# Three-layer compressed interaction network over gathered embeddings, followed by an MLP

A Trainium2 kernel in raw Bass, and a series of changes to it. Each change is traced through the code, then its result is given.

The batch of 1024 is worked in eight tiles of 128 rows, and each tile in two halves of eight embedding dimensions, so that pair `p` is `2 * it + h`. `gpsimd` gathers embedding rows, the tensor engine transposes them, the scalar engine copies them to `x0_t`, and `sync` stages them in DRAM and reloads them as `x0_rot`, `x0_shift` and the broadcast blocks of `x0_wide`. Layer 0 multiplies shifted fields and adds a square term; layers 1 and 2 form 16 product steps each on `vector` and `gpsimd` in `dve_ring` and `pool_ring`, which the tensor engine contracts into `acc`. The scalar engine applies Relu, `vector` sums over the dimensions into `features`, and the MLP runs after the last tile in the space of `x0_wide`. Every order between engines comes from counting semaphores such as `l0_made`, `layer_done` and `x0_loaded`.

## The inputs

The reference program's inputs, by name, type and shape:

~~~text
dense_ctx: float32 [1024, 16]
ids: int32 [1024, 32]
tbl_0: float32 [12500, 16]
tbl_1: float32 [125000, 16]
tbl_2: float32 [12500, 16]
tbl_3: float32 [12500, 16]
tbl_4: float32 [1000, 16]
tbl_5: float32 [1250, 16]
tbl_6: float32 [1250, 16]
tbl_7: float32 [1250, 16]
tbl_8: float32 [125000, 16]
tbl_9: float32 [1250, 16]
tbl_10: float32 [1250, 16]
tbl_11: float32 [1250, 16]
tbl_12: float32 [1000, 16]
tbl_13: float32 [1000, 16]
tbl_14: float32 [12500, 16]
tbl_15: float32 [1000, 16]
tbl_16: float32 [1000, 16]
tbl_17: float32 [125000, 16]
tbl_18: float32 [1000, 16]
tbl_19: float32 [1000, 16]
tbl_20: float32 [12500, 16]
tbl_21: float32 [12500, 16]
tbl_22: float32 [1250, 16]
tbl_23: float32 [1250, 16]
tbl_24: float32 [1000, 16]
tbl_25: float32 [12500, 16]
tbl_26: float32 [125000, 16]
tbl_27: float32 [12500, 16]
tbl_28: float32 [12500, 16]
tbl_29: float32 [1000, 16]
tbl_30: float32 [1000, 16]
tbl_31: float32 [125000, 16]
W_top1: float32 [208, 512]
b_top1: float32 [512]
W_top2: float32 [512, 256]
b_top2: float32 [256]
W_top3: float32 [256, 1]
L0_rec_W0: float32 [32, 32, 64]
L0_rec_W1: float32 [32, 64, 64]
L0_rec_W2: float32 [32, 64, 64]
~~~

## The kernel

This version passes the check below.

~~~python
from contextlib import ExitStack
import concourse.bass as bass
from concourse import mybir
F32 = mybir.dt.float32
I32 = mybir.dt.int32
ALU = mybir.AluOpType
ACT = mybir.ActivationFunctionType
AX_X = mybir.AxisListType.X
P = 128
BATCH = 1024
FIELDS = 32
DIM = 16
HK = 64
LAYERS = 3
TILES = BATCH // P
PAIRS = 2 * TILES
D_CHUNK = 4
CHUNK = D_CHUNK * P
WIDE = 2 * CHUNK
ROWS = FIELDS * DIM
STEPS = FIELDS // 2
Q = P // FIELDS
SHIFT_TILES = 4
WRAP = Q * SHIFT_TILES
ROW_TILES = ROWS // P
POOL_STEPS = {(0, 1): (4, 9, 14), (0, 2): (5, 10, 14), (1, 1): (4, 9, 14), (1, 2): (3, 6, 9, 12, 15)}
POOL_STEPS_FIRST = {(0, 1): (), (0, 2): (), (1, 1): (7, 15), (1, 2): (5, 11)}
PHASES = tuple(POOL_STEPS)
DVE_RING, POOL_RING = 5, 2
GATHERED_AFTER = {(0, 1): (4, 4, 4), (0, 2): (2, 3, 3), (1, 1): (4, 4, 4), (1, 2): (0, 0, 0, 0, 0)}
L0_EARLY = {10: (0,), 12: (1,)}
L0_LATE = (2, 3)
BLOCK = 4
FIRST_STEP = {1: 0, 2: 2 * BLOCK}
H1, H2 = 512, 256
HALF = 512
REST = HK + DIM
MLP_LOADS = 16 * 6
def pool_steps(it, h, layer):
    first = isinstance(it, int) and it == 0
    return (POOL_STEPS_FIRST if first else POOL_STEPS)[h, layer]
def dve_steps(it, h, layer):
    return tuple(t for t in range(STEPS) if t not in pool_steps(it, h, layer))
def in_tile(steps, it, h, layer):
    return sum(len(steps(it, *phase)) for phase in PHASES[:PHASES.index((h, layer))])
def made_before(steps, it, h, layer):
    whole = [sum(len(steps(i, *phase)) for phase in PHASES) for i in (0, 1)]
    if isinstance(it, int) and it == 0:
        return in_tile(steps, it, h, layer)
    return whole[1] * (it - 1) + (whole[0] + in_tile(steps, it, h, layer))
assert sum(map(sum, GATHERED_AFTER.values())) == FIELDS
for _ring, _steps in ((DVE_RING, dve_steps), (POOL_RING, pool_steps)):
    assert all(sum(len(_steps(i, *phase)) for phase in PHASES) % _ring == 0 for i in (0, 1))
def cin_tower(nc, dense_ctx, ids, tables, w_top1, b_top1, w_top2, b_top2, w_top3,
              w0_ab, w0_ba, w0_diag, w1, w2, ident, out):
    with ExitStack() as ctx:
        def sb(name, shape, dt=F32):
            return ctx.enter_context(nc.sbuf_tensor(name, shape, dt))
        def psum(name, shape):
            return ctx.enter_context(nc.psum_tensor(name, shape, F32))
        def sem(name):
            return ctx.enter_context(nc.semaphore(name))
        x0_rows = nc.dram_tensor("x0_rows", (TILES * (FIELDS + WRAP), DIM * P), F32, kind="Internal").ap()
        x0_wide = sb("x0_wide", [P, 6, BLOCK * WIDE])
        dve_ring = sb("dve_ring", [P, DVE_RING, WIDE])
        pool_ring = sb("pool_ring", [P, POOL_RING, WIDE])
        l0_ring = sb("l0_ring", [P, SHIFT_TILES, WIDE])
        gathered = sb("gathered", [P, ROWS])
        x0_t = sb("x0_t", [P, ROW_TILES, P])
        x0_rot = sb("x0_rot", [P, WIDE])
        x0_shift = sb("x0_shift", [P, SHIFT_TILES, WIDE])
        squares = sb("squares", [FIELDS, WIDE])
        x_sb = [sb(f"x_sb{l}", [P, WIDE]) for l in range(2)]
        layer_out = sb("layer_out", [P, LAYERS, 2, CHUNK])
        z_half = sb("z_half", [P, P])
        z_low = sb("z_low", [HK, P])
        features = sb("features", [P, 2, BATCH])
        w0_sb = sb("w0_sb", [P, SHIFT_TILES, HK])
        w0d_sb = sb("w0d_sb", [FIELDS, HK])
        w_sb = [sb(f"w_sb{l}", [P, STEPS, HK]) for l in (1, 2)]
        ident_sb = sb("ident_sb", [P, P])
        idx = sb("idx", [P, TILES, FIELDS], I32)
        acc = [psum(f"acc{i}", [P, CHUNK]) for i in range(2)]
        x_ps = [psum(f"x_ps{l}", [P, WIDE]) for l in range(2)]
        x0_rot_ps = psum("x0_rot_ps", [P, WIDE])
        gathered1 = pool_ring[:, 0, 0:ROWS]
        w0b_sb = pool_ring[:, 1, 0:SHIFT_TILES * HK].rearrange("p (t k) -> p t k", k=HK)
        dense = pool_ring[:, 1, CHUNK:CHUNK + TILES * DIM].rearrange("p (t f) -> p t f", f=DIM)
        free0 = x0_wide[:, 0:2, :].rearrange("p a n -> p (a n)")
        free1 = x0_wide[:, 2:4, :].rearrange("p a n -> p (a n)")
        taken = [0]
        def mlp(n, rows=P):
            taken[0] += n
            return free0[0:rows, taken[0] - n:taken[0]]
        wt1 = mlp(2 * H1).rearrange("p (c j) -> p c j", c=2)
        wt2 = mlp(H1 // P * H2).rearrange("p (c j) -> p c j", j=H2)
        wt3 = mlp(H2 // P)
        b1 = mlp(H1 // P)
        b2 = mlp(H2 // P)
        y_sb = mlp(BATCH, 1)
        h1 = free1[:, 0:H1 // P * BATCH].rearrange("p (c n) -> p c n", n=BATCH)
        h2 = free1[:, H1 // P * BATCH:(H1 + H2) // P * BATCH].rearrange("p (c n) -> p c n", n=BATCH)
        weights = sem("weights")
        weights_b = sem("weights_b")
        w0_added = sem("w0_added")
        idx_loaded = sem("idx_loaded")
        idx_moved = sem("idx_moved")
        first_gathered = [sem(f"first_gathered{j}") for j in range(ROW_TILES)]
        tile1_gathered = sem("tile1_gathered")
        rows_gathered = sem("rows_gathered")
        turned_made = sem("turned_made")
        x0_t_made = sem("x0_t_made")
        x0_staged = sem("x0_staged")
        rot_loaded = sem("rot_loaded")
        shift_loaded = sem("shift_loaded")
        rot_ps_made = sem("rot_ps_made")
        squares_made = sem("squares_made")
        x0_loaded = [sem(f"x0_loaded{i}") for i in range(6)]
        l0_made = sem("l0_made")
        l0_used = sem("l0_used")
        dve_made = sem("dve_made")
        dve_used = sem("dve_used")
        pool_made = sem("pool_made")
        pool_used = sem("pool_used")
        layer_done = [sem(f"layer_done{l}") for l in range(LAYERS)]
        x_ps_made = [sem(f"x_ps_made{l}") for l in range(2)]
        x_sb_made = [sem(f"x_sb_made{l}") for l in range(2)]
        layer_out_made = sem("layer_out_made")
        z_half_made = sem("z_half_made")
        z_low_made = sem("z_low_made")
        z_made = sem("z_made")
        dense_loaded = sem("dense_loaded")
        mlp_loaded = sem("mlp_loaded")
        dense_turned = sem("dense_turned")
        dense_made = sem("dense_made")
        mlp_done = sem("mlp_done")
        h1_made = sem("h1_made")
        h2_made = sem("h2_made")
        y_made = sem("y_made")
        y_written = sem("y_written")
        def out_count(layer, p):
            if layer == 0:
                return 1 if isinstance(p, int) and p == 0 else 3 * p
            if isinstance(p, int) and p == PAIRS - 1:
                return 3 * p + (2 if layer == 1 else 3)
            return 3 * p + (2 if layer == 1 else 4)
        def block_slot(h, block):
            return 2 * h + block if block < 2 else 2 + block
        def block_loads(it, h, block):
            return 32 * (it + 1) if block < 2 else 32 * (2 * it + h + 1)
        def staged(tile):
            first = 16 * (ROW_TILES + WRAP * DIM // P)
            return first + 32 * tile
        def rows_of(tile):
            return x0_rows[bass.ts(tile, FIELDS + WRAP), :]
        def turned(j):
            first = j % 2 * CHUNK + j // 2 * P
            return x0_rot_ps[:, first:first + P]
        def step_at(layer, t):
            return (FIRST_STEP[layer] + t) % STEPS
        def x0_step(h, layer, t):
            t = step_at(layer, t)
            return x0_wide[:, block_slot(h, t // BLOCK), (t % BLOCK) * WIDE:(t % BLOCK + 1) * WIDE]
        def iterations(eng, body):
            body(0)
            with eng.Fori(1, TILES - 2) as it:
                body(it)
            body(TILES - 2)
            body(TILES - 1)
        def there(it, ahead):
            return not isinstance(it, int) or it + ahead < TILES
        block = ctx.enter_context(nc.Block())
        @block.sync
        def _(sp):
            def stage(tile, parts):
                rows = rows_of(tile).rearrange("f (d b) -> (f d) b", b=P).rearrange("(j p) b -> p j b", p=P)
                for first, src in ((0, parts), (ROW_TILES, [j for j in parts if j < WRAP * DIM // P])):
                    if src:
                        dst = rows[:, first + src[0]:first + src[-1] + 1, :]
                        sp.dma_start(dst, x0_t[:, src[0]:src[-1] + 1, :]).then_inc(x0_staged, 16)
            def load_block(tile, h, blk):
                slot = block_slot(h, blk)
                rows = rows_of(tile)[2 * BLOCK * blk:2 * BLOCK * (blk + 1), h * WIDE:(h + 1) * WIDE]
                rows = rows.rearrange("(t a) n -> a t n", a=2)
                for a in range(2):
                    dst = x0_wide[a * HK:(a + 1) * HK, slot, :].rearrange("p (t n) -> p t n", n=WIDE)
                    src = rows[a].unsqueeze(0).broadcast_to([HK, BLOCK, WIDE])
                    sp.dma_start(dst, src).then_inc(x0_loaded[slot], 16)
            def load_rot(tile, h):
                for q in range(Q):
                    rows = rows_of(tile)[q:q + FIELDS, h * WIDE:(h + 1) * WIDE]
                    sp.dma_start(x0_rot[q * FIELDS:(q + 1) * FIELDS, :], rows).then_inc(rot_loaded, 16)
            def load_shift(tile, h):
                for q in range(Q):
                    rows = rows_of(tile)[Q:, h * WIDE:(h + 1) * WIDE]
                    row = rows.ap[0][0]
                    src = bass.AP(rows.tensor, rows.offset, [[row, FIELDS], [Q * row, SHIFT_TILES], list(rows.ap[1])])
                    sp.dma_start(x0_shift[q * FIELDS:(q + 1) * FIELDS, :, :], src).then_inc(shift_loaded, 16)
            def block_read(it, h, blk):
                last = (BLOCK * blk - FIRST_STEP[2]) % STEPS + BLOCK
                def through(steps):
                    return made_before(steps, it, h, 2) + sum(t < last for t in steps(it, h, 2))
                sp.wait_ge(dve_made, through(dve_steps))
                sp.nop(nofuse=True)
                if not isinstance(it, int) or through(pool_steps) > 0:
                    sp.wait_ge(pool_made, through(pool_steps))
            def load_operands(tile, h, p):
                if h == 0:
                    sp.wait_ge(x0_staged, staged(tile))
                    sp.nop(nofuse=True)
                sp.wait_ge(squares_made, p + 2)
                sp.nop(nofuse=True)
                load_rot(tile, h)
                sp.wait_ge(l0_made, SHIFT_TILES * (p + 2))
                sp.nop(nofuse=True)
                load_shift(tile, h)
            sp.dma_start(idx[:], ids.rearrange("(t p) f -> p t f", p=P)).then_inc(idx_loaded, 16)
            sp.dma_start(dense, dense_ctx.rearrange("(t p) f -> p t f", p=P)).then_inc(dense_loaded, 16)
            sp.dma_start(ident_sb[:], ident).then_inc(weights, 16)
            sp.dma_start(w0_sb[:], w0_ab).then_inc(weights, 16)
            sp.dma_start(w0d_sb[:], w0_diag).then_inc(weights, 16)
            sp.dma_start(w_sb[0][:], w1.rearrange("m h k -> (m h) k").rearrange("(t p) k -> p t k", p=P)).then_inc(weights, 16)
            sp.dma_start(w_sb[1][:], w2.rearrange("m h k -> (m h) k").rearrange("(t p) k -> p t k", p=P)).then_inc(weights, 16)
            sp.dma_start(w0b_sb[:], w0_ba).then_inc(weights_b, 16)
            for j in range(ROW_TILES):
                sp.wait_ge(x0_t_made, j + 1)
                stage(0, [j])
                sp.wait_ge(x0_staged, 16 * (j + 1 + min(j + 1, WRAP * DIM // P)))
                if j < ROW_TILES - 1:
                    load_block(0, 0, j)
            load_rot(0, 0)
            load_shift(0, 0)
            load_block(0, 0, ROW_TILES - 1)
            sp.wait_ge(squares_made, 1)
            load_rot(0, 1)
            sp.wait_ge(l0_made, SHIFT_TILES)
            load_shift(0, 1)
            load_block(0, 1, 0)
            load_block(0, 1, 1)
            def body(it):
                for h in range(2):
                    p = 2 * it + h
                    start = h == 0 and isinstance(it, int) and it == 0
                    if not start and there(it, 1):
                        load_operands(it + 1, h, p)
                    for blk in (2, 3):
                        if h == 0 or there(it, 1):
                            block_read(it, h, blk)
                            load_block(it + h, 1 - h, blk)
                        if blk == 2 and (start or h == 1 and there(it, 2)):
                            sp.wait_ge(x0_t_made, ROW_TILES + it + h + 1)
                            stage(it + h + 1, list(range(ROW_TILES)))
                    if start:
                        load_operands(it + 1, h, p)
                    if there(it, 1):
                        for blk in (0, 1):
                            block_read(it, h, blk)
                            load_block(it + 1, h, blk)
            iterations(sp, body)
            block_read(TILES - 1, 0, 1)
            sp.dma_start(wt1[:, 0, :], w_top1[0:P, :]).then_inc(mlp_loaded, 16)
            sp.dma_start(wt1[0:REST, 1, :], w_top1[P:, :]).then_inc(mlp_loaded, 16)
            sp.dma_start(wt2, w_top2.rearrange("(c p) j -> p c j", p=P)).then_inc(mlp_loaded, 16)
            sp.dma_start(wt3, w_top3).then_inc(mlp_loaded, 16)
            sp.dma_start(b1, b_top1).then_inc(mlp_loaded, 16)
            sp.dma_start(b2, b_top2).then_inc(mlp_loaded, 16)
            sp.wait_ge(y_made, BATCH // HALF)
            sp.dma_start(out.rearrange("n a -> a n"), y_sb).then_inc(y_written, 16)
            sp.wait_ge(y_written, 16)
        @block.gpsimd
        def _(pool):
            def gather(slot, fields, into=gathered):
                for f in fields:
                    pool.indirect_dma_start(
                        into[:, f * DIM:(f + 1) * DIM], None, tables[f],
                        bass.IndirectOffsetOnAxis(ap=idx[:, slot, f:f + 1], axis=0)).then_inc(
                            (first_gathered[f * DIM // P], tile1_gathered, rows_gathered)[slot], 16)
            def phase(it, h, layer):
                p = 2 * it + h
                first = isinstance(it, int) and it == 0
                field = sum(sum(GATHERED_AFTER[phase]) for phase in PHASES[:PHASES.index((h, layer))])
                for i, t in enumerate(pool_steps(it, h, layer)):
                    n = made_before(pool_steps, it, h, layer) + i
                    if i == 0:
                        pool.wait_ge(x_sb_made[layer - 1], 4 * p + 4)
                    if first and i == 0:
                        pool.wait_ge(turned_made, 2 * ROW_TILES)
                    if layer == 1:
                        pool.wait_ge(x0_loaded[block_slot(h, t // BLOCK)], block_loads(it, h, t // BLOCK))
                    if not isinstance(n, int) or n >= POOL_RING:
                        pool.wait_ge(pool_used, n - POOL_RING + 1)
                    slot = (in_tile(pool_steps, it, h, layer) + i) % POOL_RING
                    nc.gpsimd.tensor_tensor(pool_ring[:, slot, :], x0_step(h, layer, t), x_sb[layer - 1][:],
                                            ALU.mult).then_inc(pool_made, 1)
                    if not first and there(it, 2):
                        if field == 0:
                            pool.wait_ge(rows_gathered, 16 * FIELDS * it)
                            nc.gpsimd.tensor_copy(idx[:, 2:3, :], idx[:, bass.ds(it + 2, 1), :]).then_inc(idx_moved, 1)
                            pool.wait_ge(idx_moved, it)
                            pool.wait_ge(turned_made, ROW_TILES * (it + 2))
                            pool.nop(nofuse=True)
                        gather(2, range(field, field + GATHERED_AFTER[h, layer][i]))
                        field += GATHERED_AFTER[h, layer][i]
            pool.wait_ge(idx_loaded, 16)
            gather(0, range(FIELDS))
            pool.wait_ge(w0_added, Q)
            gather(1, range(FIELDS), into=gathered1)
            pool.wait_ge(turned_made, ROW_TILES)
            gather(2, range(FIELDS))
            def body(it):
                for h, layer in PHASES:
                    phase(it, h, layer)
            iterations(pool, body)
        @block.scalar
        def _(act):
            def take_turned(tile):
                act.wait_ge(turned_made, ROW_TILES * (tile + 1))
                act.wait_ge(x0_staged, staged(tile - 1))
                rows = x0_rot_ps[:].rearrange("p (k s b) -> p s k b", k=2, b=P)[:, 0:ROW_TILES // 2]
                nc.scalar.copy(x0_t[:].rearrange("p (s k) b -> p s k b", k=2), rows).then_inc(x0_t_made, 1)
            def take_x0(p):
                act.wait_ge(rot_loaded, 16 * Q * (p + 1))
                if not isinstance(p, int) or p > 0:
                    act.wait_ge(l0_made, SHIFT_TILES * p)
                    act.wait_ge(layer_done[0], p)
                nc.scalar.copy(x0_rot_ps[:], x0_rot[:]).then_inc(rot_ps_made, 1)
                nc.scalar.activation(squares[:], x0_rot[0:FIELDS, :], ACT.Square).then_inc(squares_made, 1)
            def finish(layer, p, h, tile):
                a = acc[h]
                act.wait_ge(layer_done[layer], p + 1)
                if layer < 2:
                    for c in range(2):
                        for half in range(2):
                            nc.scalar.activation(x_ps[layer][half * HK:(half + 1) * HK, c * CHUNK:(c + 1) * CHUNK],
                                                 a[c * HK:(c + 1) * HK, :], ACT.Relu).then_inc(x_ps_made[layer], 1)
                if not isinstance(tile, int) or tile > 0:
                    act.wait_ge(z_half_made, LAYERS * (tile - 1) + (layer + 1))
                nc.scalar.activation(layer_out[:, layer, h, :], a[:], ACT.Relu).then_inc(layer_out_made, 1)
                if layer < 2:
                    act.wait_ge(layer_out_made, out_count(layer, p))
                    for c in range(2):
                        for half in range(2):
                            nc.scalar.copy(x_sb[layer][half * HK:(half + 1) * HK, c * CHUNK:(c + 1) * CHUNK],
                                           layer_out[c * HK:(c + 1) * HK, layer, h, :]).then_inc(x_sb_made[layer], 1)
            def lower(layer, tile):
                act.wait_ge(z_half_made, LAYERS * tile + (layer + 1))
                if not isinstance(tile, int) or tile + layer > 0:
                    act.wait_ge(z_made, LAYERS * tile + layer)
                nc.scalar.copy(z_low[:], z_half[HK:P, :]).then_inc(z_low_made, 1)
            act.wait_ge(dense_turned, 1)
            for c in range(2):
                nc.scalar.copy(features[HK:REST, 1, c * CHUNK:(c + 1) * CHUNK],
                               x0_rot_ps[0:DIM, c * CHUNK:(c + 1) * CHUNK]).then_inc(dense_made, 1)
            for j in range(ROW_TILES):
                act.wait_ge(turned_made, j + 1)
                nc.scalar.copy(x0_t[:, j, :], turned(j)).then_inc(x0_t_made, 1)
            take_x0(0)
            finish(0, 0, 0, 0)
            def body(it):
                for h in range(2):
                    p = 2 * it + h
                    if h == 0 or there(it, 1):
                        take_x0(p + 1)
                    finish(1, p, h, it)
                    if h == 1:
                        lower(0, it)
                    elif not (isinstance(it, int) and it == 0):
                        lower(2, it - 1)
                    if h == 0:
                        finish(0, p + 1, 1, it)
                    elif there(it, 1):
                        finish(0, p + 1, 0, it + 1)
                    if h == 1 and there(it, 2) or h == 0 and isinstance(it, int) and it == 0:
                        take_turned(it + h + 1)
                    if h == 1:
                        lower(1, it)
                    finish(2, p, h, it)
            iterations(act, body)
            lower(2, TILES - 1)
            done = 0
            for width, bias, dst, made in ((H1, b1, h1, h1_made), (H2, b2, h2, h2_made)):
                for n in range(BATCH // HALF):
                    for j in range(width // P):
                        bank = x_ps[done % 4 // 2][:, done % 2 * CHUNK:(done % 2 + 1) * CHUNK]
                        done += 1
                        act.wait_ge(mlp_done, done)
                        nc.scalar.activation(dst[:, j, n * HALF:(n + 1) * HALF], bank, ACT.Relu,
                                             bias=bias[:, j:j + 1]).then_inc(made, 1)
            for n in range(BATCH // HALF):
                done += 1
                act.wait_ge(mlp_done, done)
                nc.scalar.copy(y_sb[:, n * HALF:(n + 1) * HALF], acc[n][32 * n:32 * n + 1, :]).then_inc(y_made, 1)
        @block.vector
        def _(dve):
            def products(it, h, layer, between):
                p = 2 * it + h
                steps = dve_steps(it, h, layer)
                for i, t in enumerate(steps):
                    n = made_before(dve_steps, it, h, layer) + i
                    if i == 0:
                        dve.wait_ge(x_ps_made[layer - 1], 4 * p + 4)
                    if layer == 1 and (i == 0 or t // BLOCK > steps[i - 1] // BLOCK):
                        dve.wait_ge(x0_loaded[block_slot(h, t // BLOCK)], block_loads(it, h, t // BLOCK))
                    if not isinstance(n, int) or n >= DVE_RING:
                        dve.wait_ge(dve_used, n - DVE_RING + 1)
                    slot = (in_tile(dve_steps, it, h, layer) + i) % DVE_RING
                    nc.vector.tensor_tensor(dve_ring[:, slot, :], x0_step(h, layer, t), x_ps[layer - 1][:],
                                            ALU.mult).then_inc(dve_made, 1)
                    if i + 1 in between:
                        between[i + 1]()
            def sum_over_d(layer, tile):
                dve.wait_ge(layer_out_made, out_count(layer, 2 * tile + 1))
                if not isinstance(tile, int) or tile + layer > 0:
                    dve.wait_ge(z_low_made, LAYERS * tile + layer)
                    dve.wait_ge(z_made, LAYERS * tile + layer)
                nc.vector.tensor_reduce(z_half[:],
                                        layer_out[:, layer].rearrange("p h (d b) -> p b (h d)", b=P),
                                        AX_X, ALU.add).then_inc(z_half_made, 1)
            def join_chunks(layer, tile):
                rows = slice(HK, P) if layer == 1 else slice(0, HK)
                dve.wait_ge(z_low_made, LAYERS * tile + (layer + 1))
                nc.vector.tensor_tensor(features[rows, layer // 2, bass.ts(tile, P)], z_half[0:HK, :],
                                        z_low[:], ALU.add).then_inc(z_made, 1)
            def l0_products(p, tiles):
                for t in tiles:
                    if t == 0:
                        dve.wait_ge(rot_ps_made, p + 1)
                        dve.wait_ge(shift_loaded, 16 * Q * (p + 1))
                    if not isinstance(p, int) or p > 0:
                        dve.wait_ge(l0_used, SHIFT_TILES * (p - 1) + (t + 1))
                    nc.vector.tensor_tensor(l0_ring[:, t, :], x0_shift[:, t, :], x0_rot_ps[:],
                                            ALU.mult).then_inc(l0_made, 1)
            dve.wait_ge(weights, 80)
            dve.wait_ge(weights_b, 16)
            nc.vector.tensor_tensor(w0_sb[:, 0:SHIFT_TILES - 1, :], w0_sb[:, 0:SHIFT_TILES - 1, :],
                                    w0b_sb[:, 0:SHIFT_TILES - 1, :], ALU.add).then_inc(w0_added, 1)
            for q in range(1, Q):
                rows = slice(q * FIELDS, (q + 1) * FIELDS)
                nc.vector.tensor_tensor(w0_sb[rows, SHIFT_TILES - 1, :], w0_sb[rows, SHIFT_TILES - 1, :],
                                        w0b_sb[rows, SHIFT_TILES - 1, :], ALU.add).then_inc(w0_added, 1)
            l0_products(0, range(SHIFT_TILES))
            def body(it):
                first = isinstance(it, int) and it == 0
                for h in range(2):
                    p = 2 * it + h
                    ahead = h == 0 or there(it, 1)
                    products(it, h, 1, {i: lambda tiles=tiles: l0_products(p + 1, tiles)
                                        for i, tiles in L0_EARLY.items()} if ahead else {})
                    if h == 1:
                        sum_over_d(0, it)
                    elif not first:
                        sum_over_d(2, it - 1)
                    if ahead:
                        l0_products(p + 1, L0_LATE)
                    if h == 1:
                        products(it, h, 2, {3: lambda: join_chunks(0, it), 6: lambda: sum_over_d(1, it),
                                            10: lambda: join_chunks(1, it)})
                    else:
                        products(it, h, 2, {} if first else {3: lambda: join_chunks(2, it - 1)})
            iterations(dve, body)
            sum_over_d(2, TILES - 1)
            join_chunks(2, TILES - 1)
        @block.tensor
        def _(pe):
            def turn(j, rows=gathered):
                nc.tensor.transpose(turned(j), rows[:, j * P:(j + 1) * P],
                                    ident_sb[:]).then_inc(turned_made, 1)
            def turn_tile(tile, p):
                start = isinstance(tile, int) and tile == 1
                pe.wait_ge(tile1_gathered if start else rows_gathered, 16 * FIELDS * (1 if start else tile - 1))
                pe.wait_ge(l0_made, SHIFT_TILES * (p + 2))
                for j in range(ROW_TILES):
                    turn(j, gathered1 if start else gathered)
            def layer0(p, h):
                if not isinstance(p, int) or p > 1:
                    pe.wait_ge(layer_out_made, 3 * p - 2)
                for t in range(SHIFT_TILES):
                    pe.wait_ge(l0_made, SHIFT_TILES * p + t + 1)
                    for c in range(2):
                        last = nc.tensor.matmul(acc[h][c * HK:(c + 1) * HK, :], w0_sb[:, t, :],
                                                l0_ring[:, t, c * CHUNK:(c + 1) * CHUNK], start=(t == 0), stop=False)
                    last.then_inc(l0_used, 1)
                pe.wait_ge(squares_made, p + 1)
                for c in range(2):
                    last = nc.tensor.matmul(acc[h][c * HK:(c + 1) * HK, :], w0d_sb[:],
                                            squares[:, c * CHUNK:(c + 1) * CHUNK], start=False, stop=True)
                last.then_inc(layer_done[0], 1)
            def contract(it, h, layer, between):
                p = 2 * it + h
                pe.wait_ge(layer_out_made, out_count(layer - 1, p))
                i_dve = i_pool = 0
                for t in range(STEPS):
                    if t in pool_steps(it, h, layer):
                        pe.wait_ge(pool_made, made_before(pool_steps, it, h, layer) + i_pool + 1)
                        tile = pool_ring[:, (in_tile(pool_steps, it, h, layer) + i_pool) % POOL_RING, :]
                        used = pool_used
                        i_pool += 1
                    else:
                        pe.wait_ge(dve_made, made_before(dve_steps, it, h, layer) + i_dve + 1)
                        tile = dve_ring[:, (in_tile(dve_steps, it, h, layer) + i_dve) % DVE_RING, :]
                        used = dve_used
                        i_dve += 1
                    for c in range(2):
                        last = nc.tensor.matmul(acc[h][c * HK:(c + 1) * HK, :], w_sb[layer - 1][:, step_at(layer, t), :],
                                                tile[:, c * CHUNK:(c + 1) * CHUNK],
                                                start=(t == 0), stop=(t == STEPS - 1))
                    last.then_inc(used, 1)
                    if t == STEPS - 1:
                        n = (i_pool if used is pool_used else i_dve)
                        steps = pool_steps if used is pool_used else dve_steps
                        pe.wait_ge(used, made_before(steps, it, h, layer) + n)
                        pe.sem_inc(layer_done[layer], 1)
                    if t in between:
                        between[t]()
            pe.wait_ge(dense_loaded, 16)
            pe.wait_ge(weights, 80)
            for t in range(TILES):
                last = nc.tensor.matmul(x0_rot_ps[0:DIM, t * P:(t + 1) * P],
                                        dense[:, t, :], ident_sb[:], start=True, stop=True)
            last.then_inc(dense_turned, 1)
            pe.wait_ge(dense_made, 2)
            for j in range(ROW_TILES):
                pe.wait_ge(first_gathered[j], 16 * FIELDS // ROW_TILES)
                if j >= 2:
                    pe.wait_ge(x0_t_made, j - 1)
                turn(j)
            pe.wait_ge(w0_added, Q)
            layer0(0, 0)
            def body(it):
                for h in range(2):
                    p = 2 * it + h
                    ahead = h == 0 or there(it, 1)
                    contract(it, h, 1, {})
                    if ahead:
                        layer0(p + 1, 1 - h)
                    turns = h == 1 and there(it, 2) or h == 0 and isinstance(it, int) and it == 0
                    contract(it, h, 2, {3: lambda: turn_tile(it + h + 1, p)} if turns else {})
            iterations(pe, body)
            pe.wait_ge(mlp_loaded, MLP_LOADS)
            done = 0
            for n in range(BATCH // HALF):
                cols = slice(n * HALF, (n + 1) * HALF)
                pe.wait_ge(z_made, LAYERS * HALF // P * (n + 1))
                for j in range(H1 // P):
                    out_cols = slice(j * P, (j + 1) * P)
                    bank = x_ps[done % 4 // 2][:, done % 2 * CHUNK:(done % 2 + 1) * CHUNK]
                    if done >= 4:
                        pe.wait_ge(h1_made, done - 3)
                    nc.tensor.matmul(bank, wt1[:, 0, out_cols], features[:, 0, cols], start=True, stop=False)
                    nc.tensor.matmul(bank, wt1[0:REST, 1, out_cols], features[0:REST, 1, cols],
                                     start=False, stop=True).then_inc(mlp_done, 1)
                    done += 1
            for n in range(BATCH // HALF):
                cols = slice(n * HALF, (n + 1) * HALF)
                pe.wait_ge(h1_made, H1 // P * (n + 1) if n else 8 - 4)
                for j in range(H2 // P):
                    bank = x_ps[done % 4 // 2][:, done % 2 * CHUNK:(done % 2 + 1) * CHUNK]
                    if done - 3 <= 8:
                        pe.wait_ge(h1_made, done - 3)
                    for c in range(H1 // P):
                        last = nc.tensor.matmul(bank, wt2[:, c, j * P:(j + 1) * P], h1[:, c, cols],
                                                start=(c == 0), stop=(c == H1 // P - 1))
                    last.then_inc(mlp_done, 1)
                    done += 1
            pe.wait_ge(h2_made, H2 // P * BATCH // HALF)
            for c in range(H2 // P):
                for n in range(BATCH // HALF):
                    last = nc.tensor.matmul(acc[n][32 * n:32 * n + 1, :], wt3[:, c:c + 1],
                                            h2[:, c, n * HALF:(n + 1) * HALF],
                                            start=(c == 0), stop=(c == H2 // P - 1))
                    if c == H2 // P - 1:
                        last.then_inc(mlp_done, 1)
def kernel(**inputs):
    import numpy as np
    import concourse.bacc as bacc
    from concourse.bass_utils import run_bass_kernel_spmd
    w0 = np.asarray(inputs["L0_rec_W0"])
    q, m, t = np.meshgrid(np.arange(Q), np.arange(FIELDS), np.arange(SHIFT_TILES), indexing="ij")
    a = ((m + q) % FIELDS).reshape(P, SHIFT_TILES)
    b = ((m + Q * (t + 1)) % FIELDS).reshape(P, SHIFT_TILES)
    arrays = {"w0_ab": w0[a, b], "w0_ba": w0[b, a], "w0_diag": w0[np.arange(FIELDS), np.arange(FIELDS)],
              "ident": np.eye(P, dtype=np.float32)}
    for name in ("b_top1", "b_top2", "W_top3"):
        arrays[name] = np.asarray(inputs[name]).reshape(-1, P).T
    for name in ["dense_ctx", "ids", "W_top1", "W_top2", "L0_rec_W1", "L0_rec_W2"] + \
            [f"tbl_{f}" for f in range(FIELDS)]:
        arrays[name] = np.asarray(inputs[name])
    nc = bacc.Bacc("TRN2", target_bir_lowering=False, num_devices=1)
    ap, feed = {}, {}
    for name, value in arrays.items():
        feed[f"in_{name}"] = np.ascontiguousarray(value)
        ap[name] = nc.dram_tensor(f"in_{name}", value.shape, mybir.dt.from_np(value.dtype), kind="ExternalInput").ap()
    out = nc.dram_tensor("out_y", (BATCH, 1), F32, kind="ExternalOutput").ap()
    cin_tower(nc, ap["dense_ctx"], ap["ids"], [ap[f"tbl_{f}"] for f in range(FIELDS)], ap["W_top1"], ap["b_top1"],
              ap["W_top2"], ap["b_top2"], ap["W_top3"], ap["w0_ab"], ap["w0_ba"], ap["w0_diag"],
              ap["L0_rec_W1"], ap["L0_rec_W2"], ap["ident"], out)
    result = run_bass_kernel_spmd(nc, [feed], core_ids=[0])
    return result.results[0]["out_y"]
~~~

## The check

Each version is built for the chip and then run in the instruction-level simulator with its race detector on. The run must end, and the outputs must be finite and agree with the reference within bounds. A version can fail by a data race (a PSUM bank conflict among them), a semaphore race, a deadlock, NaN or inf, wrong values, a read of memory that it has not written, or a refusal by the build. The simulator fills memory that was never written with NaN and refuses most reads of bytes that still belong to an earlier tile.

## Change 1, to the kernel above

~~~diff
--- before.py
+++ after.py
@@ -208,11 +208,9 @@
                 if h == 0:
                     sp.wait_ge(x0_staged, staged(tile))
                     sp.nop(nofuse=True)
-                sp.wait_ge(squares_made, p + 2)
+                sp.wait_ge(layer_done[0], p + 2)
                 sp.nop(nofuse=True)
                 load_rot(tile, h)
-                sp.wait_ge(l0_made, SHIFT_TILES * (p + 2))
-                sp.nop(nofuse=True)
                 load_shift(tile, h)
             sp.dma_start(idx[:], ids.rearrange("(t p) f -> p t f", p=P)).then_inc(idx_loaded, 16)
             sp.dma_start(dense, dense_ctx.rearrange("(t p) f -> p t f", p=P)).then_inc(dense_loaded, 16)
~~~

`load_operands` now waits once, on `layer_done[0]` at `p + 2`, instead of on `squares_made` and then `l0_made`. Two things are to be checked: whether that count follows the last reads of `x0_rot` and `x0_shift` for pair `p + 1`, and whether the tensor engine can reach the end of `layer0(p + 1, 1 - h)` using only loads `sync` issued before that wait.

The call `load_operands(it + 1, h, p)` overwrites the operands of pair `p + 1`. In `layer0(p + 1, 1 - h)` the tensor engine waits for `l0_made` up to `4 * (p + 2)` and for `squares_made` at `p + 2` before the matmul that raises `layer_done[0]` to `p + 2`. Those counts follow the four reads of `x0_shift` and the square's read of `x0_rot`; the copy's read precedes the first product through `rot_ps_made`. Both reloads are covered.

Before that `layer0` comes `contract(it, h, 1, {})`. Its blocks 0 and 1 were loaded an iteration earlier or in the preamble, its blocks 2 and 3 a half earlier or in the preamble, and the operands of pair `p + 1` likewise. The wait for `layer_out_made` at `3 * p + 1` is met by `finish(2, ...)` of pair `p - 1`.

In the first half `load_operands` stands after `sp.wait_ge(x0_t_made, ROW_TILES + it + h + 1)`. That fifth count comes from `take_turned(1)` after `turn_tile` inside `contract(0, 0, 2, ...)`, which the tensor engine enters after `layer0(1, 1)`. Every half can proceed.

Verdict: it passes the check.

Result: the version passed the check.

## Change 2, to the kernel above

~~~diff
--- before.py
+++ after.py
@@ -79,13 +79,13 @@
         w0d_sb = sb("w0d_sb", [FIELDS, HK])
         w_sb = [sb(f"w_sb{l}", [P, STEPS, HK]) for l in (1, 2)]
         ident_sb = sb("ident_sb", [P, P])
-        idx = sb("idx", [P, TILES, FIELDS], I32)
+        idx = sb("idx", [P, FIELDS], I32)
+        dense = sb("dense", [P, TILES, DIM])
         acc = [psum(f"acc{i}", [P, CHUNK]) for i in range(2)]
         x_ps = [psum(f"x_ps{l}", [P, WIDE]) for l in range(2)]
         x0_rot_ps = psum("x0_rot_ps", [P, WIDE])
         gathered1 = pool_ring[:, 0, 0:ROWS]
         w0b_sb = pool_ring[:, 1, 0:SHIFT_TILES * HK].rearrange("p (t k) -> p t k", k=HK)
-        dense = pool_ring[:, 1, CHUNK:CHUNK + TILES * DIM].rearrange("p (t f) -> p t f", f=DIM)
         free0 = x0_wide[:, 0:2, :].rearrange("p a n -> p (a n)")
         free1 = x0_wide[:, 2:4, :].rearrange("p a n -> p (a n)")
         taken = [0]
@@ -104,9 +104,7 @@
         weights_b = sem("weights_b")
         w0_added = sem("w0_added")
         idx_loaded = sem("idx_loaded")
-        idx_moved = sem("idx_moved")
         first_gathered = [sem(f"first_gathered{j}") for j in range(ROW_TILES)]
-        tile1_gathered = sem("tile1_gathered")
         rows_gathered = sem("rows_gathered")
         turned_made = sem("turned_made")
         x0_t_made = sem("x0_t_made")
@@ -172,6 +170,8 @@
         block = ctx.enter_context(nc.Block())
         @block.sync
         def _(sp):
+            def load_idx(tile):
+                sp.dma_start(idx[:], ids[bass.ts(tile, P), :]).then_inc(idx_loaded, 16)
             def stage(tile, parts):
                 rows = rows_of(tile).rearrange("f (d b) -> (f d) b", b=P).rearrange("(j p) b -> p j b", p=P)
                 for first, src in ((0, parts), (ROW_TILES, [j for j in parts if j < WRAP * DIM // P])):
@@ -214,8 +214,8 @@
                 sp.wait_ge(l0_made, SHIFT_TILES * (p + 2))
                 sp.nop(nofuse=True)
                 load_shift(tile, h)
-            sp.dma_start(idx[:], ids.rearrange("(t p) f -> p t f", p=P)).then_inc(idx_loaded, 16)
-            sp.dma_start(dense, dense_ctx.rearrange("(t p) f -> p t f", p=P)).then_inc(dense_loaded, 16)
+            load_idx(0)
+            sp.dma_start(dense[:], dense_ctx.rearrange("(t p) f -> p t f", p=P)).then_inc(dense_loaded, 16)
             sp.dma_start(ident_sb[:], ident).then_inc(weights, 16)
             sp.dma_start(w0_sb[:], w0_ab).then_inc(weights, 16)
             sp.dma_start(w0d_sb[:], w0_diag).then_inc(weights, 16)
@@ -237,10 +237,15 @@
             load_shift(0, 1)
             load_block(0, 1, 0)
             load_block(0, 1, 1)
+            sp.wait_ge(rows_gathered, 16 * FIELDS)
+            load_idx(2)
             def body(it):
                 for h in range(2):
                     p = 2 * it + h
                     start = h == 0 and isinstance(it, int) and it == 0
+                    if h == 0 and not start and there(it, 2):
+                        sp.wait_ge(rows_gathered, 16 * FIELDS * (it + 1))
+                        load_idx(it + 2)
                     if not start and there(it, 1):
                         load_operands(it + 1, h, p)
                     for blk in (2, 3):
@@ -269,12 +274,12 @@
             sp.wait_ge(y_written, 16)
         @block.gpsimd
         def _(pool):
-            def gather(slot, fields, into=gathered):
+            def gather(fields, into=gathered, first=False):
                 for f in fields:
                     pool.indirect_dma_start(
                         into[:, f * DIM:(f + 1) * DIM], None, tables[f],
-                        bass.IndirectOffsetOnAxis(ap=idx[:, slot, f:f + 1], axis=0)).then_inc(
-                            (first_gathered[f * DIM // P], tile1_gathered, rows_gathered)[slot], 16)
+                        bass.IndirectOffsetOnAxis(ap=idx[:, f:f + 1], axis=0)).then_inc(
+                            first_gathered[f * DIM // P] if first else rows_gathered, 16)
             def phase(it, h, layer):
                 p = 2 * it + h
                 first = isinstance(it, int) and it == 0
@@ -294,19 +299,19 @@
                                             ALU.mult).then_inc(pool_made, 1)
                     if not first and there(it, 2):
                         if field == 0:
-                            pool.wait_ge(rows_gathered, 16 * FIELDS * it)
-                            nc.gpsimd.tensor_copy(idx[:, 2:3, :], idx[:, bass.ds(it + 2, 1), :]).then_inc(idx_moved, 1)
-                            pool.wait_ge(idx_moved, it)
+                            pool.wait_ge(idx_loaded, 16 * (it + 3))
                             pool.wait_ge(turned_made, ROW_TILES * (it + 2))
                             pool.nop(nofuse=True)
-                        gather(2, range(field, field + GATHERED_AFTER[h, layer][i]))
+                        gather(range(field, field + GATHERED_AFTER[h, layer][i]))
                         field += GATHERED_AFTER[h, layer][i]
             pool.wait_ge(idx_loaded, 16)
-            gather(0, range(FIELDS))
+            gather(range(FIELDS), first=True)
+            pool.wait_ge(idx_loaded, 32)
             pool.wait_ge(w0_added, Q)
-            gather(1, range(FIELDS), into=gathered1)
+            gather(range(FIELDS), into=gathered1)
+            pool.wait_ge(idx_loaded, 48)
             pool.wait_ge(turned_made, ROW_TILES)
-            gather(2, range(FIELDS))
+            gather(range(FIELDS))
             def body(it):
                 for h, layer in PHASES:
                     phase(it, h, layer)
@@ -466,11 +471,10 @@
                 nc.tensor.transpose(turned(j), rows[:, j * P:(j + 1) * P],
                                     ident_sb[:]).then_inc(turned_made, 1)
             def turn_tile(tile, p):
-                start = isinstance(tile, int) and tile == 1
-                pe.wait_ge(tile1_gathered if start else rows_gathered, 16 * FIELDS * (1 if start else tile - 1))
+                pe.wait_ge(rows_gathered, 16 * FIELDS * tile)
                 pe.wait_ge(l0_made, SHIFT_TILES * (p + 2))
                 for j in range(ROW_TILES):
-                    turn(j, gathered1 if start else gathered)
+                    turn(j, gathered1 if isinstance(tile, int) and tile == 1 else gathered)
             def layer0(p, h):
                 if not isinstance(p, int) or p > 1:
                     pe.wait_ge(layer_out_made, 3 * p - 2)
~~~

`idx` shrinks to one tile's indices, which `load_idx` refills for later tiles, `dense` gets its own tensor, and `rows_gathered` counts every tile after the first. Two things are to be checked: whether each refill of `idx` waits until the previous tile's gathers have read it, and whether each `idx_loaded` count awaited by `gpsimd` is reached by loads `sync` can issue by then.

Each load of `idx` after the first waits on `rows_gathered`, to which every tile after tile 0 adds 32 * 16 = 512. `load_idx(2)` waits for 512, and `load_idx(it + 2)` for `16 * FIELDS * (it + 1)`, the end of tile `it + 1`. A refill therefore comes after the gathers that read the old indices.

`idx_loaded` grows by 16 per `load_idx`. `load_idx(0)` brings it to 16, and `gpsimd` issues tile 0's gathers, which raise `first_gathered` and leave `rows_gathered` at 0. `gpsimd` then stops at `pool.wait_ge(idx_loaded, 32)`. The next call on `sync` is `load_idx(2)`, behind `sp.wait_ge(rows_gathered, 16 * FIELDS)`; `sync` reaches it because tile 0 and pair 0 need only `first_gathered` and earlier loads.

The 512 must come from `gather(range(FIELDS), into=gathered1)`, which stands behind the wait for 32. `gpsimd` holds `sync` and `sync` holds `gpsimd`, with counts 16 and 0. A second fault, that this load would give the tile-1 gather the ids of tile 2, lies behind the closed circle.

Verdict: it deadlocks.

Result: the version deadlocked.

~~~text
DeadlockException: Deadlock detected!
simulate(): machine quiescent with 12 timeline(s) still parked — deadlock:
  Core 0: PL waits for SP, SP waits for PL.
  The program has branches, so an instruction said to be still to come may never run.
  Core 0: PL is stuck at I-610 (EventSemaphore, just before kernel.py:279): idx_loaded (Sem103) is 16 and must be >= 32. SP I-105 (DMACopy, kernel.py:174) would add 16, but SP is stuck at it; 1 more instruction would add to it.
  Core 0: SP is stuck at I-105 (DMACopy, kernel.py:174): rows_gathered (Sem108) is 0 and must be >= 512. PL I-613 (DMACopy, kernel.py:279) would add 16, but comes 2 instructions after I-610, where PL is stuck; 95 more instructions would add to it.
[cut]
~~~

## Change 3, on top of change 1

~~~diff
--- before.py
+++ after.py
@@ -23,13 +23,13 @@
 SHIFT_TILES = 4
 WRAP = Q * SHIFT_TILES
 ROW_TILES = ROWS // P
-POOL_STEPS = {(0, 1): (4, 9, 14), (0, 2): (5, 10, 14), (1, 1): (4, 9, 14), (1, 2): (3, 6, 9, 12, 15)}
+POOL_STEPS = {(0, 1): (4, 9, 14), (0, 2): (5, 10, 15), (1, 1): (4, 9, 14), (1, 2): (4, 7, 10, 13, 15)}
 POOL_STEPS_FIRST = {(0, 1): (), (0, 2): (), (1, 1): (7, 15), (1, 2): (5, 11)}
 PHASES = tuple(POOL_STEPS)
-DVE_RING, POOL_RING = 5, 2
-GATHERED_AFTER = {(0, 1): (4, 4, 4), (0, 2): (2, 3, 3), (1, 1): (4, 4, 4), (1, 2): (0, 0, 0, 0, 0)}
-L0_EARLY = {10: (0,), 12: (1,)}
-L0_LATE = (2, 3)
+DVE_RING, POOL_RING = 10, 2
+GATHERED_AFTER = {(0, 1): (3, 3, 6), (0, 2): (2, 2, 4), (1, 1): (3, 3, 6), (1, 2): (0, 0, 0, 0, 0)}
+L0_EARLY = {12: (0,)}
+L0_LATE = (1, 2, 3)
 BLOCK = 4
 FIRST_STEP = {1: 0, 2: 2 * BLOCK}
 H1, H2 = 512, 256
@@ -64,12 +64,11 @@
         x0_wide = sb("x0_wide", [P, 6, BLOCK * WIDE])
         dve_ring = sb("dve_ring", [P, DVE_RING, WIDE])
         pool_ring = sb("pool_ring", [P, POOL_RING, WIDE])
-        l0_ring = sb("l0_ring", [P, SHIFT_TILES, WIDE])
         gathered = sb("gathered", [P, ROWS])
         x0_t = sb("x0_t", [P, ROW_TILES, P])
         x0_rot = sb("x0_rot", [P, WIDE])
+        squares = x0_rot[0:FIELDS, :]
         x0_shift = sb("x0_shift", [P, SHIFT_TILES, WIDE])
-        squares = sb("squares", [FIELDS, WIDE])
         x_sb = [sb(f"x_sb{l}", [P, WIDE]) for l in range(2)]
         layer_out = sb("layer_out", [P, LAYERS, 2, CHUNK])
         z_half = sb("z_half", [P, P])
@@ -117,7 +116,6 @@
         squares_made = sem("squares_made")
         x0_loaded = [sem(f"x0_loaded{i}") for i in range(6)]
         l0_made = sem("l0_made")
-        l0_used = sem("l0_used")
         dve_made = sem("dve_made")
         dve_used = sem("dve_used")
         pool_made = sem("pool_made")
@@ -229,9 +227,8 @@
             load_rot(0, 0)
             load_shift(0, 0)
             load_block(0, 0, ROW_TILES - 1)
-            sp.wait_ge(squares_made, 1)
+            sp.wait_ge(layer_done[0], 1)
             load_rot(0, 1)
-            sp.wait_ge(l0_made, SHIFT_TILES)
             load_shift(0, 1)
             load_block(0, 1, 0)
             load_block(0, 1, 1)
@@ -320,9 +317,9 @@
                 act.wait_ge(rot_loaded, 16 * Q * (p + 1))
                 if not isinstance(p, int) or p > 0:
                     act.wait_ge(l0_made, SHIFT_TILES * p)
-                    act.wait_ge(layer_done[0], p)
                 nc.scalar.copy(x0_rot_ps[:], x0_rot[:]).then_inc(rot_ps_made, 1)
-                nc.scalar.activation(squares[:], x0_rot[0:FIELDS, :], ACT.Square).then_inc(squares_made, 1)
+                act.wait_ge(rot_ps_made, p + 1)
+                nc.scalar.activation(squares, squares, ACT.Square).then_inc(squares_made, 1)
             def finish(layer, p, h, tile):
                 a = acc[h]
                 act.wait_ge(layer_done[layer], p + 1)
@@ -424,9 +421,7 @@
                     if t == 0:
                         dve.wait_ge(rot_ps_made, p + 1)
                         dve.wait_ge(shift_loaded, 16 * Q * (p + 1))
-                    if not isinstance(p, int) or p > 0:
-                        dve.wait_ge(l0_used, SHIFT_TILES * (p - 1) + (t + 1))
-                    nc.vector.tensor_tensor(l0_ring[:, t, :], x0_shift[:, t, :], x0_rot_ps[:],
+                    nc.vector.tensor_tensor(x0_shift[:, t, :], x0_shift[:, t, :], x0_rot_ps[:],
                                             ALU.mult).then_inc(l0_made, 1)
             dve.wait_ge(weights, 80)
             dve.wait_ge(weights_b, 16)
@@ -475,9 +470,8 @@
                 for t in range(SHIFT_TILES):
                     pe.wait_ge(l0_made, SHIFT_TILES * p + t + 1)
                     for c in range(2):
-                        last = nc.tensor.matmul(acc[h][c * HK:(c + 1) * HK, :], w0_sb[:, t, :],
-                                                l0_ring[:, t, c * CHUNK:(c + 1) * CHUNK], start=(t == 0), stop=False)
-                    last.then_inc(l0_used, 1)
+                        nc.tensor.matmul(acc[h][c * HK:(c + 1) * HK, :], w0_sb[:, t, :],
+                                                x0_shift[:, t, c * CHUNK:(c + 1) * CHUNK], start=(t == 0), stop=False)
                 pe.wait_ge(squares_made, p + 1)
                 for c in range(2):
                     last = nc.tensor.matmul(acc[h][c * HK:(c + 1) * HK, :], w0d_sb[:],
~~~

Layer-0 products and squares are now made in place in `x0_shift` and `x0_rot`, `l0_ring` and `l0_used` go, `DVE_RING` becomes 10, and the step tables change. Two things are to be checked: whether every reload of `x0_shift` and `x0_rot` follows the `layer0` matmuls that read them, and whether `take_x0` stays correctly ordered without its wait on `layer_done[0]`.

`layer0` now reads `x0_shift[:, t, ...]` and `squares`, which is `x0_rot[0:FIELDS, :]`, and its final matmul raises `layer_done[0]`. The Trainium skill's page "TensorE: Matmul & The Clock Gate" states that matmuls complete in program order, so that count covers the earlier reads too. The preamble reload waits for 1 and `load_operands` for `p + 2`, the end of `layer0(p + 1, 1 - h)`. The loads raising `shift_loaded` to `16 * Q * (p + 1)` thus follow `layer0` of pair `p - 1`, which also covers the dropped `l0_used`.

`take_x0(p)` waits for `rot_loaded` at `64 * (p + 1)`, and those loads were issued after `layer_done[0]` reached `p`, so the removed wait is implied. `l0_made` at `4 * p` still guards `x0_rot_ps`. The copy reads all of `x0_rot`, and `act.wait_ge(rot_ps_made, p + 1)` holds the in-place square until that read is complete.

The ring's extra 20,480 bytes equal the 16,384 and 4,096 released. Tiles make 60 or 50 vector products, both multiples of 10, and gather 12 + 8 + 12 = 32 fields.

Verdict: it passes the check.

Result: the version passed the check.

## Change 4, to the kernel above

~~~diff
--- before.py
+++ after.py
@@ -79,13 +79,13 @@
         w0d_sb = sb("w0d_sb", [FIELDS, HK])
         w_sb = [sb(f"w_sb{l}", [P, STEPS, HK]) for l in (1, 2)]
         ident_sb = sb("ident_sb", [P, P])
-        idx = sb("idx", [P, TILES, FIELDS], I32)
+        idx = sb("idx", [P, FIELDS], I32)
+        dense = sb("dense", [P, TILES, DIM])
         acc = [psum(f"acc{i}", [P, CHUNK]) for i in range(2)]
         x_ps = [psum(f"x_ps{l}", [P, WIDE]) for l in range(2)]
         x0_rot_ps = psum("x0_rot_ps", [P, WIDE])
         gathered1 = pool_ring[:, 0, 0:ROWS]
         w0b_sb = pool_ring[:, 1, 0:SHIFT_TILES * HK].rearrange("p (t k) -> p t k", k=HK)
-        dense = pool_ring[:, 1, CHUNK:CHUNK + TILES * DIM].rearrange("p (t f) -> p t f", f=DIM)
         free0 = x0_wide[:, 0:2, :].rearrange("p a n -> p (a n)")
         free1 = x0_wide[:, 2:4, :].rearrange("p a n -> p (a n)")
         taken = [0]
@@ -104,9 +104,7 @@
         weights_b = sem("weights_b")
         w0_added = sem("w0_added")
         idx_loaded = sem("idx_loaded")
-        idx_moved = sem("idx_moved")
         first_gathered = [sem(f"first_gathered{j}") for j in range(ROW_TILES)]
-        tile1_gathered = sem("tile1_gathered")
         rows_gathered = sem("rows_gathered")
         turned_made = sem("turned_made")
         x0_t_made = sem("x0_t_made")
@@ -172,6 +170,8 @@
         block = ctx.enter_context(nc.Block())
         @block.sync
         def _(sp):
+            def load_idx(tile):
+                sp.dma_start(idx[:], ids[bass.ts(tile, P), :]).then_inc(idx_loaded, 16)
             def stage(tile, parts):
                 rows = rows_of(tile).rearrange("f (d b) -> (f d) b", b=P).rearrange("(j p) b -> p j b", p=P)
                 for first, src in ((0, parts), (ROW_TILES, [j for j in parts if j < WRAP * DIM // P])):
@@ -214,8 +214,8 @@
                 sp.wait_ge(l0_made, SHIFT_TILES * (p + 2))
                 sp.nop(nofuse=True)
                 load_shift(tile, h)
-            sp.dma_start(idx[:], ids.rearrange("(t p) f -> p t f", p=P)).then_inc(idx_loaded, 16)
-            sp.dma_start(dense, dense_ctx.rearrange("(t p) f -> p t f", p=P)).then_inc(dense_loaded, 16)
+            load_idx(0)
+            sp.dma_start(dense[:], dense_ctx.rearrange("(t p) f -> p t f", p=P)).then_inc(dense_loaded, 16)
             sp.dma_start(ident_sb[:], ident).then_inc(weights, 16)
             sp.dma_start(w0_sb[:], w0_ab).then_inc(weights, 16)
             sp.dma_start(w0d_sb[:], w0_diag).then_inc(weights, 16)
@@ -228,6 +228,7 @@
                 sp.wait_ge(x0_staged, 16 * (j + 1 + min(j + 1, WRAP * DIM // P)))
                 if j < ROW_TILES - 1:
                     load_block(0, 0, j)
+            load_idx(1)
             load_rot(0, 0)
             load_shift(0, 0)
             load_block(0, 0, ROW_TILES - 1)
@@ -237,10 +238,15 @@
             load_shift(0, 1)
             load_block(0, 1, 0)
             load_block(0, 1, 1)
+            sp.wait_ge(rows_gathered, 16 * FIELDS)
+            load_idx(2)
             def body(it):
                 for h in range(2):
                     p = 2 * it + h
                     start = h == 0 and isinstance(it, int) and it == 0
+                    if h == 0 and not start and there(it, 2):
+                        sp.wait_ge(rows_gathered, 16 * FIELDS * (it + 1))
+                        load_idx(it + 2)
                     if not start and there(it, 1):
                         load_operands(it + 1, h, p)
                     for blk in (2, 3):
@@ -269,12 +275,12 @@
             sp.wait_ge(y_written, 16)
         @block.gpsimd
         def _(pool):
-            def gather(slot, fields, into=gathered):
+            def gather(fields, into=gathered, first=False):
                 for f in fields:
                     pool.indirect_dma_start(
                         into[:, f * DIM:(f + 1) * DIM], None, tables[f],
-                        bass.IndirectOffsetOnAxis(ap=idx[:, slot, f:f + 1], axis=0)).then_inc(
-                            (first_gathered[f * DIM // P], tile1_gathered, rows_gathered)[slot], 16)
+                        bass.IndirectOffsetOnAxis(ap=idx[:, f:f + 1], axis=0)).then_inc(
+                            first_gathered[f * DIM // P] if first else rows_gathered, 16)
             def phase(it, h, layer):
                 p = 2 * it + h
                 first = isinstance(it, int) and it == 0
@@ -294,19 +300,19 @@
                                             ALU.mult).then_inc(pool_made, 1)
                     if not first and there(it, 2):
                         if field == 0:
-                            pool.wait_ge(rows_gathered, 16 * FIELDS * it)
-                            nc.gpsimd.tensor_copy(idx[:, 2:3, :], idx[:, bass.ds(it + 2, 1), :]).then_inc(idx_moved, 1)
-                            pool.wait_ge(idx_moved, it)
+                            pool.wait_ge(idx_loaded, 16 * (it + 3))
                             pool.wait_ge(turned_made, ROW_TILES * (it + 2))
                             pool.nop(nofuse=True)
-                        gather(2, range(field, field + GATHERED_AFTER[h, layer][i]))
+                        gather(range(field, field + GATHERED_AFTER[h, layer][i]))
                         field += GATHERED_AFTER[h, layer][i]
             pool.wait_ge(idx_loaded, 16)
-            gather(0, range(FIELDS))
+            gather(range(FIELDS), first=True)
+            pool.wait_ge(idx_loaded, 32)
             pool.wait_ge(w0_added, Q)
-            gather(1, range(FIELDS), into=gathered1)
+            gather(range(FIELDS), into=gathered1)
+            pool.wait_ge(idx_loaded, 48)
             pool.wait_ge(turned_made, ROW_TILES)
-            gather(2, range(FIELDS))
+            gather(range(FIELDS))
             def body(it):
                 for h, layer in PHASES:
                     phase(it, h, layer)
@@ -466,11 +472,10 @@
                 nc.tensor.transpose(turned(j), rows[:, j * P:(j + 1) * P],
                                     ident_sb[:]).then_inc(turned_made, 1)
             def turn_tile(tile, p):
-                start = isinstance(tile, int) and tile == 1
-                pe.wait_ge(tile1_gathered if start else rows_gathered, 16 * FIELDS * (1 if start else tile - 1))
+                pe.wait_ge(rows_gathered, 16 * FIELDS * tile)
                 pe.wait_ge(l0_made, SHIFT_TILES * (p + 2))
                 for j in range(ROW_TILES):
-                    turn(j, gathered1 if start else gathered)
+                    turn(j, gathered1 if isinstance(tile, int) and tile == 1 else gathered)
             def layer0(p, h):
                 if not isinstance(p, int) or p > 1:
                     pe.wait_ge(layer_out_made, 3 * p - 2)
~~~

`idx` shrinks to one tile's indices, refilled by `load_idx` for every tile, `dense` gets its own tensor, and `rows_gathered` counts every tile after the first. Two things are to be checked: whether `load_idx(1)` and later refills wait until all gathers reading the old `idx` have finished, and whether every `idx_loaded` wait in `gpsimd` is met without `sync` waiting on those same gathers.

`load_idx(1)` stands after the staging loop, whose last pass waited for `x0_t_made` at 4. That count follows transpose 3, and the tensor engine had waited for each `first_gathered[j]` at 128, eight gathers of 16. All 32 tile-0 gathers are complete before `idx` is overwritten. `load_idx(2)` waits for `rows_gathered` at 512, to which only tile 1's gathers can have added by then, since tile 2's stand behind `pool.wait_ge(idx_loaded, 48)`. In the loop, `load_idx(it + 2)` waits for `512 * (it + 1)`, the end of tile `it + 1`.

The loads raise `idx_loaded` to 16, 32 and 48. The 32 needs tile 0's gathers, issued before `gpsimd` waits for it; the 48 needs tile 1's, issued before that wait.

In iteration `it`, `gpsimd` waits for `16 * (it + 3)`, the load of tile `it + 2`. `sync` needs tile `it + 1`'s gathers for it, issued an iteration earlier or in the preamble, and products through iteration `it - 1`. Each load rests on earlier `gpsimd` work. Storage also fits: `idx` releases 896 bytes and `dense` takes 512.

Verdict: it passes the check.

Result: the version passed the check.
